# A change to a kernel

A Trainium2 kernel in raw Bass. Each change is traced through the code before it is run; then its result is given, and at the end why.

## The inputs

From the reference program:

~~~python
kernel_name = 'mk_cond_seq_d2_seqx_r4_2eda0f'
~~~

The reference program's inputs, by name, type and shape:

~~~text
x: float32 [128, 64, 256]
itok_B_0_2: int32 [128]
itok_B_0_15: int32 [128]
L0_cond_w1_nr: float32 [256, 256]
L0_cond_b1_nr: float32 [256]
L0_cond_w2_nr: float32 [256, 256]
L0_cond_b2_nr: float32 [256]
L0_cond_w1_tsr: float32 [256, 256]
L0_cond_b1_tsr: float32 [256]
L0_cond_w2_tsr: float32 [256, 256]
L0_cond_b2_tsr: float32 [256]
L0_cond_w1_sr: float32 [256, 512]
L0_cond_b1_sr: float32 [512]
L0_cond_w2_sr: float32 [512, 256]
L0_cond_b2_sr: float32 [256]
L0_cond_w3_sr: float32 [256, 256]
L0_cond_b3_sr: float32 [256]
L0_cond_gamma: float32 [256]
L0_cond_beta: float32 [256]
L1_cond_down_W: float32 [64, 256]
L1_cond_down_b: float32 [64]
L1_cond_up_W: float32 [256, 64]
L1_cond_up_b: float32 [256]
L1_cond_expert_W: float32 [16, 64, 64]
L1_cond_expert_b: float32 [16, 64]
L1_cond_domain_emb: float32 [16, 64]
L1_cond_ln_gamma: float32 [256]
L1_cond_ln_beta: float32 [256]
~~~

## The kernel

This version passes the check below.

~~~python
from contextlib import ExitStack
import concourse.bass as bass
from concourse import mybir
ALU = mybir.AluOpType
ACT = mybir.ActivationFunctionType
F32 = mybir.dt.float32
F32R = mybir.dt.float32r
I32 = mybir.dt.int32
U32 = mybir.dt.uint32
ET = mybir.EngineType
NB = 128
TOK = 64
D = 256
A = 64
E = 16
NV = E + 2
G = 4
NG = 35
NGMIN = 32
NS = NG * G
EPS = 1e-5
XB = 21
C_LTRI = 0
C_IOTA = 128
C_IOTA4 = C_IOTA + NS
C_ADD8 = C_IOTA4 + 4
C_B = C_ADD8 + 8
C_B2 = C_B + 1
C_ROWS = C_B2 + 1
C_END = C_ROWS + NS
V_B1 = 0
V_B2 = 8
V_B2SR = 14
V_G1 = 16
V_BE1 = 18
V_DB = 20
V_END = 21
W1OFF = {0: (0, 256), 1: (512, 256), 2: (1024, 512)}
SR = 2
LATE = 31
W1SEQ = (2, 0, 1)
PE_ORDER = [('L1', -1), ('XP0', -2), ('XP1', -2), ('HP1', -2), ('HP0', -2), ('L2', -1), ('EX0', -4), ('HT', -3), ('EX1', -4),
            ('T', 1)]
ACT_ORDER = [('Gf', -1), ('AB0', -2), ('AB1', -2), ('Th', 1), ('Gsr', 0), ('G2', -3), ('F', -5), ('TH', -2)]
DVE_ORDER = [('C0', -1), ('E1', -1), ('C1', -1), ('Hf', 0), ('BM0', -3), ('X21', -3), ('B2', -4), ('Tl', 2), ('D2', -4),
             ('Hsr', 1), ('Zl', -2), ('BM1', -3), ('BN1', 0), ('BN0', 0), ('AM', -3), ('AG', 0), ('X20', -2),
             ('E2', -3)]
POOL_ORDER = [('O', -4), ('R2', -2), ('R1', 1), ('S', 1)]
def routed_experts_kernel(nc, x, cd, cst, ident, vec, w1, w2t, w2, dn, we, upx, be, rows, out):
    with ExitStack() as ctx:
        def sb(name, shape, dt):
            return ctx.enter_context(nc.sbuf_tensor("sb_" + name, shape, dt))
        def sem(name):
            return ctx.enter_context(nc.semaphore(name))
        psT, psH0, psH1, psY0, psY1, psZ, psU0, psU1 = [
            ctx.enter_context(nc.psum_tensor("ps_" + n, [128, 512], F32))
            for n in ("T", "H0", "H1", "Y0", "Y1", "Z", "U0", "U1")]
        psH = (psH0, psH1)
        psY = (psY0, psY1)
        psU = (psU0, psU1)
        cds = sb("cd", [NB, 2], I32)
        csts = sb("cst", [128, C_END], F32)
        idn = sb("idn", [128, 128], F32)
        ones = sb("ones", [128, 128], F32)
        msk = sb("msk", [128, 8], I32)
        clsf = sb("clsf", [128, 1], F32)
        ohlt = sb("ohlt", [128, 8], F32)
        ai = sb("ai", [128, 8], I32)
        am = sb("am", [128, 8], I32)
        posj = sb("posj", [128, 8], F32)
        pos = sb("pos", [128, 1], F32)
        Vm = sb("Vm", [128, 5], F32)
        Msel = sb("Msel", [128, NS], F32)
        ri = sb("ri", [5, NS], I32)
        gi = sb("gi", [5, 36], I32)
        vecs = sb("vec", [128, V_END], F32)
        w1h = sb("w1h", [128, 2048], F32R)
        w1l = sb("w1l", [128, 2048], F32R)
        wt = sb("wt", [128, 4, 2, 2, D + A], F32R)
        l2h = sb("l2h", [128, 4, D], F32R)
        l2l = sb("l2l", [128, 4, D], F32R)
        b1t = sb("b1t", [128, 5, 4], F32)
        b2t = sb("b2t", [128, 4, 2], F32)
        dns = sb("dn", [128, 2, 2 * A], F32)
        g1 = sb("g1", [128, 2, A], F32)
        gc = sb("gc", [128, 2, A], F32)
        xtab = sb("xtab", [128, 2, D], F32R)
        cb = sb("cb", [128, 1], F32)
        upxs = sb("upx", [A + 2, D], F32)
        bes = sb("be", [A, 2 * E], F32)
        bcol = sb("bcol", [A + 2, NV], F32)
        ch = sb("ch", [NV, D], F32R)
        cl = sb("cl", [NV, D], F32R)
        utab = sb("utab", [128, NV, 2, D], F32R)
        rws = sb("rows", [128, 3, D], F32)
        nhalf = sb("nhalf", [128, 2], F32)
        tmp = sb("tmp", [128, 2], F32)
        xb = sb("xb", [128, XB, 2, D], F32)
        w1r = xb[:, 4:8, :, :].rearrange("p a b c -> p (a b c)")
        w2r = xb[:, 8:13, :, :].rearrange("p a b c -> p (a b) c")
        w2ts = xb[:, 13:16, :, :]
        wes = xb[0:A, 16:21, :, :].rearrange("p a b c -> p (a b c)")[:, 0:NV * 2 * A].rearrange(
            "p (a b) -> p a b", a=NV)
        xh = sb("xh", [128, 3, 2, D], F32R)
        xl = sb("xl", [128, 3, 2, D], F32R)
        hh = sb("hh", [128, 2, 2, D], F32R)
        hl = sb("hl", [128, 2, 2, D], F32R)
        h1h = sb("h1h", [128, 4, D], F32R)
        h1l = sb("h1l", [128, 4, D], F32R)
        st1 = sb("st1", [128, 2, 2, 6], F32)
        mv1 = sb("mv1", [128, 2, 2, 2], F32)
        ve1 = sb("ve1", [128, 2, 2], F32)
        rs1 = sb("rs1", [128, 3, 2], F32)
        t1 = sb("t1", [128, 3, 2, D], F32)
        ab = sb("ab", [128, 2, 2, 2 * A], F32)
        ss = sb("ss", [128, 2, 2, A], F32)
        th = sb("th", [128, 2, 2, 2, A], F32)
        p2 = sb("p2", [128, 2, 2, 3, A], F32R)
        p1 = sb("p1", [128, 2, 2, 3, A], F32R)
        x2 = sb("x2", [128, 2, 2, D], F32)
        st2 = sb("st2", [128, 2, 2, 6], F32)
        mv2 = sb("mv2", [128, 2, 2, 2], F32)
        ve2 = sb("ve2", [128, 2, 2], F32)
        rs2 = sb("rs2", [128, 2, 2], F32)
        nb2 = sb("nb2", [128, 2, 2], F32)
        zf = sb("zf", [128, 2, 2, D], F32)
        of = sb("of", [128, 2, 2, D], F32)
        s_cd, s_cst, s_idn, s_vec, s_dn, s_we, s_up, s_be, s_rw, s_w2t, s_w2, s_l2, s_c = [
            sem("ld_" + n) for n in "cd cst idn vec dn we up be rw w2t w2 l2 c".split()]
        s_w1 = [sem(f"ld_w1_{k}") for k in range(3)]
        s_x = [sem(f"ld_x{k}") for k in range(XB)]
        s_o = [sem(f"st_o{k}") for k in range(2)]
        done = {n: sem("d_" + n) for n in (
            "msk clsf ohlt vcol var rank ai am pos msel rows route ones nhalf zero "
            "b1p b2t g1 gm gc cb b1t w2g w1h0 w1h1 w1h2 w1l0 w1l1 w1l2 wth wtl xtab xlo w2gh w2gl "
            "l2h l2l bcol cps chi clo crow").split()}
        uP, uA, uV = [sem("u" + n) for n in "PAV"]
        pT, pL, pX, pZ, aT, aS, aG, aH, aZ, aF, vT, vS, vH, vE, vZ, vF, vB, qS, qR, qM, qO, q2 = [
            sem(n) for n in "pT pL pX pZ aT aS aG aH aZ aF vT vS vH vE vZ vF vB qS qR qM qO q2".split()]
        pY, pU, aB, vN, vA, vC, vX, vM, vW, vD, vO = [
            [sem(f"{n}{t}") for t in range(2)] for n in "pY pU aB vN vA vC vX vM vW vD vO".split()]
        block = ctx.enter_context(nc.Block())
        reason = "computed on the chip from comparisons, always in range"
        class Regs:
            def __init__(self, eng, et):
                self.eng, self.et, self.quads, self.flags, self.routed = eng, et, {}, {}, False
            def load(self, ap, lo, hi):
                if not self.routed:
                    self.routed = True
                    self.eng.wait_ge(done["route"], 1)
                _, v = nc.values_load_multi_w_load_instructions(
                    ap, engines=[self.et], min_val=lo, max_val=hi,
                    skip_runtime_bounds_check_because=reason)
                return v
            def cls(self, g):
                q = g // 4
                if q not in self.quads:
                    self.quads.pop(q - 3, None)
                    self.quads[q] = self.load(gi[2:3, 4 * q:4 * q + 4], 0, 3)
                return self.quads[q][g % 4]
            def live(self, g):
                if not self.flags:
                    v = self.load(gi[4:5, NGMIN:NGMIN + 4], 0, 1)
                    for k in range(NG - NGMIN):
                        self.flags[NGMIN + k] = v[k]
                return self.flags[g]
        def run(eng, regs, g, fn):
            if g < 0 or g >= NG:
                return
            regs.cls(g)
            if g >= NGMIN:
                with eng.If(regs.live(g) != 0):
                    fn(g)
            else:
                fn(g)
        def steps(eng, regs, order, stages, after):
            lags = [lag for _, lag in order]
            for it in range(-max(lags), NG - min(lags)):
                for name, lag in order:
                    g = it + lag
                    run(eng, regs, g, stages[name])
                    for fn in after.get((name, g), ()):
                        fn()
        def both(stages, **fns):
            for name, fn in fns.items():
                for t in range(2):
                    stages[f"{name}{t}"] = lambda g, fn=fn, t=t: fn(g, t)
            return stages
        @block.sync
        def _(sp):
            regs = Regs(sp, ET.SP)
            sp.dma_start(cds[:], cd[:]).then_inc(s_cd, 16)
            sp.dma_start(csts[:], cst[:]).then_inc(s_cst, 16)
            for k in W1SEQ:
                o, n = W1OFF[k]
                sp.dma_start(w1r[:, o:o + 2 * n], w1[:, o:o + 2 * n]).then_inc(s_w1[k], 16)
            def load(g):
                if g >= XB:
                    sp.wait_ge(pT, g - XB + 1)
                elif g == 4:
                    sp.wait_ge(done["b1p"], 1)
                    for k in range(3):
                        sp.wait_ge(done[f"w1l{k}"], 1)
                elif g == 8:
                    sp.wait_ge(done["wtl"], 1)
                    sp.wait_ge(done["l2l"], 1)
                elif g == 13:
                    sp.wait_ge(done["w2g"], 1)
                elif g == 16:
                    sp.wait_ge(uP, NV // 2)
                v = regs.load(ri[0:1, 4 * g:4 * g + 4], 0, NB - 1)
                for j in range(G):
                    sp.dma_start(xb[TOK * (j % 2):TOK * (j % 2) + TOK, g % XB, j // 2, :],
                                 x[bass.ds(v[j], 1), :, :].rearrange("a t d -> (a t) d")).then_inc(s_x[g % XB], 16)
            def store(g):
                if g < LATE:
                    sp.wait_ge(qO, g + 1)
                v = regs.load(ri[1:2, 4 * g:4 * g + 4], 0, NB + NS - 1)
                for j in range(G):
                    if g >= LATE and j % 2 == 0:
                        sp.wait_ge(vO[j // 2], g - LATE + 1)
                    sp.dma_start(out[bass.ds(v[j], 1), :, :].rearrange("a t d -> (a t) d"),
                                 of[TOK * (j % 2):TOK * (j % 2) + TOK, g % 2, j // 2, :]).then_inc(s_o[g % 2], 16)
            def last(g):
                sp.wait_ge(s_o[g % 2], 64 * (g // 2 + 1))
            run(sp, regs, 0, load)
            sp.dma_start(w2r[:, 6:10, :], w2[:, 6:10, :]).then_inc(s_l2, 16)
            run(sp, regs, 1, load)
            sp.dma_start(w2r[:, 0:6, :], w2[:, 0:6, :]).then_inc(s_w2, 16)
            sp.dma_start(w2ts, w2t[:].rearrange("p (a b c) -> p a b c", a=3, b=2)).then_inc(s_w2t, 16)
            for g in range(2, XB):
                run(sp, regs, g, load)
            for g in range(NG):
                run(sp, regs, g, store)
                run(sp, regs, XB + g, load)
            for g in range(NGMIN - 2, NG):
                run(sp, regs, g, last)
        @block.tensor
        def _(pe):
            regs = Regs(pe, ET.PE)
            doms = {}
            def w1ap(t, c, kc, m):
                o, n = W1OFF[c]
                return t[:, o + kc * n + 128 * m:o + kc * n + 128 * m + 128]
            pe.wait_ge(s_cst, 16)
            pe.wait_ge(done["ones"], 1)
            pe.wait_ge(done["ohlt"], 1)
            pe.matmul(psY0[:, 0:4], csts[:, C_LTRI:C_LTRI + 128], ohlt[:, 0:4], start=True, stop=True)
            pe.matmul(psY0[:, 4:8], ones[:], ohlt[:, 0:4], start=True, stop=True).then_inc(done["rank"], 1)
            pe.wait_ge(done["vcol"], 1)
            pe.wait_ge(done["var"], 1)
            pe.wait_ge(done["msel"], 1)
            pe.matmul(psY1[0:5, 0:NS], Vm[:], Msel[:], start=True, stop=True).then_inc(done["rows"], 1)
            pe.wait_ge(s_vec, 16)
            pe.wait_ge(s_dn, 16)
            for kc in range(2):
                pe.matmul(psU1[:, 0:1], dns[:, kc, :], vecs[:, V_BE1 + kc:V_BE1 + kc + 1],
                          start=(kc == 0), stop=(kc == 1))
            pe.wait_ge(done["g1"], 1)
            for kc in range(2):
                last = pe.matmul(psU1[:, 64:128], ones[:], g1[:, kc, :], start=(kc == 0), stop=(kc == 1))
            last.then_inc(done["gm"], 1)
            def prep_b():
                for c in W1SEQ:
                    pe.wait_ge(s_w1[c], 16)
                    for m in range(W1OFF[c][1] // 128):
                        col = 2 * c + m
                        for kc in range(2):
                            last = pe.matmul(psT[:, col:col + 1], w1ap(w1r, c, kc, m),
                                             vecs[:, V_B2 + 2 * c + kc:V_B2 + 2 * c + kc + 1],
                                             start=(kc == 0), stop=(kc == 1))
                last.then_inc(done["b1p"], 1)
            def prep_w2g():
                pe.wait_ge(done["gc"], 1)
                pe.wait_ge(done["cb"], 1)
                pe.wait_ge(s_w2t, 16)
                for c in range(3):
                    for m in range(2):
                        for kc in range(2):
                            last = pe.matmul(psU1[:, 128 + 64 * (2 * c + m):192 + 64 * (2 * c + m)],
                                             w2ts[:, c, kc, 128 * m:128 * m + 128], gc[:, kc, :],
                                             start=(kc == 0), stop=(kc == 1))
                last.then_inc(done["w2g"], 1)
            def prep_u(k):
                ps = psU0 if k % 2 == 0 else psZ
                if k == 0:
                    pe.wait_ge(s_we, 16)
                    pe.wait_ge(s_up, 16)
                if k >= 2:
                    pe.wait_ge(uV, k - 1)
                if k < NV // 2:
                    for i in range(2):
                        last = pe.matmul(ps[:, 256 * i:256 * i + 256], wes[:, 2 * k + i, :], upxs[0:A, :],
                                         start=True, stop=True)
                    last.then_inc(uP, 1)
                else:
                    pe.wait_ge(done["bcol"], 1)
                    pe.matmul(ps[0:NV, 0:D], bcol[:], upxs[:], start=True, stop=True).then_inc(done["cps"], 1)
            def T(g):
                if g == 0:
                    pe.wait_ge(s_idn, 16)
                    pe.wait_ge(done["b1t"], 1)
                if g < T_OF_XP or g >= NGMIN:
                    pe.wait_ge(s_x[g % XB], 64 * (g // XB + 1))
                pe.wait_ge(vT, g)
                for kc in range(2):
                    for t in range(2):
                        last = pe.transpose(psT[:, 256 * kc + 128 * t:256 * kc + 128 * t + 128],
                                            xb[:, g % XB, t, 128 * kc:128 * kc + 128], idn[:])
                last.then_inc(pT, 1)
            def l1chunk(g, c, bank, j, m, inc, wait=None):
                o = psH[bank][:, 256 * j:256 * j + 256]
                if wait:
                    pe.wait_ge(*wait)
                k = 0
                for kc in range(2):
                    for wa, xa in ((w1h, xh), (w1l, xh), (w1h, xl)):
                        last = pe.matmul(o, w1ap(wa, c, kc, m), xa[:, g % 3, kc, :], start=(k == 0), stop=(k == 5))
                        k += 1
                if inc:
                    last.then_inc(pL, inc)
            def L1(g):
                if g == 0:
                    for k in range(3):
                        pe.wait_ge(done[f"w1l{k}"], 1)
                c = regs.cls(g)
                with pe.If(c == SR):
                    l1chunk(g, SR, g % 2, 0, 0, 0, (vT, g + 1))
                    l1chunk(g, SR, g % 2, 1, 1, 1)
                    l1chunk(g, SR, 1 - g % 2, 0, 2, 0, (vH, g))
                    l1chunk(g, SR, 1 - g % 2, 1, 3, 1)
                with pe.Else():
                    with pe.If(c == 1):
                        l1chunk(g, 1, g % 2, 0, 0, 0, (vT, g + 1))
                        l1chunk(g, 1, g % 2, 1, 1, 3)
                    with pe.Else():
                        l1chunk(g, 0, g % 2, 0, 0, 0, (vT, g + 1))
                        l1chunk(g, 0, g % 2, 1, 1, 3)
            def L2(g):
                with pe.If(regs.cls(g) == SR):
                    pe.wait_ge(done["l2l"], 1)
                    pe.wait_ge(vS, 2 * g + 2)
                    for m in range(2):
                        k = 0
                        for kc in range(4):
                            for wa, ha in ((l2h, h1h), (l2l, h1h), (l2h, h1l)):
                                last = pe.matmul(psH[g % 2][:, 256 * m:256 * m + 256],
                                                 wa[:, kc, 128 * m:128 * m + 128],
                                                 ha[:, kc, :], start=(k == 0), stop=(k == 11))
                                k += 1
                    last.then_inc(pL, 1)
            T_OF_XP, EX_OF_XP = 3, -2
            tabs = []
            def on_xp(g, t):
                waits = [(aB[t], g)] if g else [(done["xlo"], 1)]
                h = g + T_OF_XP
                if h < NGMIN and t == 0:
                    waits.append((s_x[h % XB], 64 * (h // XB + 1)))
                if t == 1:
                    waits.append((vH, g + 1))
                return waits
            def XP(g, t):
                yt = psY[t][:, 0:2 * D].rearrange("p (a b) -> p a b", a=2)
                waits = on_xp(g, t)
                if t == 0 and g + EX_OF_XP >= 0 and g < NGMIN:
                    h = g + EX_OF_XP
                    tabs[:] = regs.load(ri[3:4, 4 * h:4 * h + 4], 0, NV - 1)
                for kc in range(2):
                    o = yt[:, :, 0:128] if kc == 0 else psY[t][:, 128:384]
                    for xa in (xh, xl):
                        if waits:
                            pe.wait_ge(*waits.pop(0))
                        last = pe.matmul(o, xa[:, g % 3, kc, 128 * t:128 * t + 128], xtab[:, kc, :],
                                         start=(kc == 0 and xa is xh), stop=False, skip_group_check=True)
                last.then_inc(pX, 1)
            def HP(g, t):
                if g == 0:
                    pe.wait_ge(done["wtl"], 1)
                    pe.wait_ge(done["w2gl"], 1)
                    pe.wait_ge(done["zero"], 6)
                c = regs.cls(g)
                k = 0
                for kc in range(2):
                    for ha, i in ((hh, 1), (hh, 0), (hl, 0)):
                        if k == 2 and t == 0 and 1 <= g + EX_OF_XP and g < NGMIN:
                            pe.wait_ge(vX[0], g + EX_OF_XP)
                        if k == 5 and t == 0 and 0 <= g + EX_OF_XP and g < NGMIN:
                            pe.wait_ge(vZ, g + EX_OF_XP + 1)
                        last = pe.matmul(psY[t][:, 0:D + A], ha[:, g % 2, kc, 128 * t:128 * t + 128],
                                         wt[:, bass.ds(c, 1), i, kc, :], start=False, stop=(k == 5),
                                         skip_group_check=True)
                        k += 1
                last.then_inc(pY[t], 1)
            def HT(g):
                pe.wait_ge(aH, 2 * g + 2)
                if g == 0:
                    pe.wait_ge(done["clo"], 1)
                for t in range(2):
                    last = pe.transpose(psZ[:, 128 * t:128 * t + 128],
                                        th[:, g % 2, t, :, :].rearrange("p a b -> p (a b)"), idn[:])
                    if t == 0 and 1 <= g - 1 < NGMIN + EX_OF_XP and g < NGMIN:
                        pe.wait_ge(vX[1], g - 1)
                last.then_inc(pZ, 1)
            def EX(g, t):
                if g == 0:
                    pe.wait_ge(s_c, 16 * 4)
                    pe.wait_ge(done["w2gl"], 1)
                if g - EX_OF_XP < NGMIN:
                    v = tabs[2 * t:2 * t + 2]
                    if t == 1 and g + 1 >= NGMIN:
                        pe.wait_ge(vX[t], g)
                else:
                    v = regs.load(ri[3:4, 4 * g + 2 * t:4 * g + 2 * t + 2], 0, NV - 1)
                    pe.wait_ge(vX[t], g)
                    pe.wait_ge(vZ, g + 1)
                for h in range(2):
                    for i, pa in ((0, p2), (1, p1)):
                        last = pe.matmul(psU[t][:, 0:D],
                                         pa[:, g % 2, t, :, :].rearrange("p a b -> p (a b)")[:, 64 * h:64 * h + 128],
                                         utab[:, bass.ds(v[h], 1), i, :],
                                         start=(h == 0 and i == 0), stop=(h == 1 and i == 1))
                last.then_inc(pU[t], 1)
            stages = both({"L1": L1, "T": T, "L2": L2, "HT": HT}, XP=XP, HP=HP, EX=EX)
            prep_u(0)
            prep_u(1)
            prep_b()
            after = {("L1", 0): [lambda: prep_u(2), lambda: prep_u(3), prep_w2g],
                     ("L2", 0): [lambda: prep_u(4), lambda: prep_u(5)],
                     ("L1", 1): [lambda: prep_u(6), lambda: prep_u(7)],
                     ("HP0", 0): [lambda: prep_u(8), lambda: prep_u(9)]}
            steps(pe, regs, PE_ORDER, stages, after)
        @block.scalar
        def _(act):
            regs = Regs(act, ET.Activation)
            act.dma_start(idn[:], ident[:]).then_inc(s_idn, 16)
            act.dma_start(vecs[:], vec[:]).then_inc(s_vec, 16)
            act.wait_ge(done["nhalf"], 1)
            act.activation(tmp[:], nhalf[:], ACT.Gelu)
            for k in W1SEQ:
                o, n = W1OFF[k]
                act.wait_ge(s_w1[k], 16)
                act.activation(w1h[:, o:o + 2 * n], w1r[:, o:o + 2 * n], ACT.Copy).then_inc(done[f"w1h{k}"], 1)
            def Th(g):
                act.wait_ge(pT, g + 1)
                if g >= 3:
                    act.wait_ge(pX, 2 * g - 4)
                c = regs.cls(g)
                for kc in range(2):
                    last = act.activation(xh[:, g % 3, kc, :], psT[:, 256 * kc:256 * kc + 256], ACT.Identity,
                                          bias=b2t[:, bass.ds(c, 1), kc:kc + 1].rearrange("p a b -> p (a b)"))
                last.then_inc(aT, 1)
            def gelu(o, ps, bias):
                act.activation(o, ps, ACT.Gelu, bias=bias)
                return act.activation(ps, ps, ACT.Gelu, bias=bias)
            def Gsr(g):
                with act.If(regs.cls(g) == SR):
                    for i in range(2):
                        bank = psH[(g + i) % 2]
                        act.wait_ge(pL, 3 * g + 1 + i)
                        for j in range(2):
                            m = 2 * i + j
                            last = gelu(h1h[:, m, :], bank[:, 256 * j:256 * j + 256], b1t[:, 4, m:m + 1])
                        last.then_inc(aS, 1)
                with act.Else():
                    act.sem_inc(aS, 2)
            def Gf(g):
                if g >= 2:
                    for t in range(2):
                        act.wait_ge(pY[t], g - 1)
                act.wait_ge(pL, 3 * g + 3)
                c = regs.cls(g)
                for m in range(2):
                    last = gelu(hh[:, g % 2, m, :], psH[g % 2][:, 256 * m:256 * m + 256],
                                b1t[:, bass.ds(c, 1), m:m + 1].rearrange("p a b -> p (a b)"))
                last.then_inc(aG, 1)
            def AB(g, t):
                act.wait_ge(vC[t], g + 1)
                if g >= 2:
                    act.wait_ge(qS, g - 1)
                act.activation(ab[:, g % 2, t, :], psY[t][:, D:D + 2 * A], ACT.Copy).then_inc(aB[t], 1)
            def TH(g):
                act.wait_ge(qR, g + 1)
                act.wait_ge(qS, g + 1)
                if g >= 2:
                    act.wait_ge(pZ, g - 1)
                for t in range(2):
                    act.activation(th[:, g % 2, t, :, :], ss[:, g % 2, t, None, :].to_broadcast([128, 2, A]), ACT.Copy,
                                   scale=rs1[:, g % 3, t:t + 1]).then_inc(aH, 1)
            def G2(g):
                act.wait_ge(pZ, g + 1)
                if g >= 2:
                    for t in range(2):
                        act.wait_ge(pU[t], g - 1)
                zv = psZ[:, 0:256].rearrange("p (t h c) -> p t h c", t=2, h=2)
                act.activation(p2[:, g % 2, :, 0::2, :], zv, ACT.Gelu, bias=cb[:])
                act.activation(zv, zv, ACT.Gelu, bias=cb[:]).then_inc(aZ, 1)
            def F(g):
                if g >= LATE:
                    return
                act.wait_ge(vB, g + 1)
                if g >= 2:
                    act.wait_ge(q2, g - 1)
                for t in range(2):
                    last = act.activation(zf[:, g % 2, t, :], x2[:, g % 2, t, :], ACT.Identity,
                                          scale=rs2[:, g % 2, t:t + 1], bias=nb2[:, g % 2, t:t + 1])
                last.then_inc(aF, 1)
            def prep_x():
                act.wait_ge(s_idn, 16)
                act.wait_ge(done["gc"], 1)
                for kc in range(2):
                    act.activation(xtab[:, kc, 0:128], idn[:], ACT.Copy)
                act.activation(xtab[:, :, 128:192], gc[:], ACT.Copy).then_inc(done["xtab"], 1)
            def prep_w():
                act.wait_ge(s_w2, 16)
                act.activation(wt[:, 0:3, 0, :, 0:D], w2r[:, 0:6, :].rearrange("p (a b) c -> p a b c", a=3),
                               ACT.Copy).then_inc(done["wth"], 1)
            def prep_l2():
                act.wait_ge(s_l2, 16)
                act.activation(l2h[:], w2r[:, 6:10, :], ACT.Copy).then_inc(done["l2h"], 1)
            def prep_g():
                act.wait_ge(done["w2g"], 1)
                act.activation(wt[:, 0:3, 0, :, D:D + A],
                               psU1[:, 128:512].rearrange("p (a b c) -> p a b c", a=3, b=2),
                               ACT.Copy).then_inc(done["w2gh"], 1)
            def prep_u(k):
                ps = psU0 if k % 2 == 0 else psZ
                if k < NV // 2:
                    act.wait_ge(uP, k + 1)
                    act.activation(utab[:, 2 * k:2 * k + 2, 0, :], ps[:].rearrange("p (a b) -> p a b", a=2),
                                   ACT.Copy).then_inc(uA, 1)
                else:
                    act.wait_ge(done["cps"], 1)
                    act.activation(ch[:], ps[0:NV, 0:D], ACT.Copy).then_inc(done["chi"], 1)
            stages = both({"TH": TH, "Gsr": Gsr, "Th": Th, "G2": G2, "Gf": Gf, "F": F}, AB=AB)
            prep_x()
            prep_u(0)
            prep_u(1)
            after = {("Th", 0): [prep_l2],
                     ("Gsr", 0): [lambda: prep_u(2), lambda: prep_u(3), prep_w, prep_g],
                     ("Gf", 0): [lambda: prep_u(4), lambda: prep_u(5)],
                     ("Gsr", 1): [lambda: prep_u(6), lambda: prep_u(7), lambda: prep_u(8), lambda: prep_u(9)]}
            steps(act, regs, ACT_ORDER, stages, after)
        @block.vector
        def _(dve):
            regs = Regs(dve, ET.DVE)
            def mark(ins, name):
                ins.then_inc(done[name], 1)
            dve.memset(msk[:, 0:4], -1)
            mark(dve.memset(msk[:, 4:8], -4), "msk")
            mark(dve.memset(ones[:], 1.0), "ones")
            mark(dve.memset(nhalf[:], -0.5), "nhalf")
            dve.memset(Vm[:, 4:5], 1.0)
            dve.memset(b1t[:, 3, 0:2], 0.0)
            dve.memset(b2t[:, 3, :], 0.0)
            dve.memset(gi[:, 35:36], 0)
            dve.wait_ge(s_cd, 16)
            dve.wait_ge(s_cst, 16)
            mark(dve.tensor_scalar(clsf[:], cds[:, 0:1].bitcast(U32), 3.0, None, ALU.min), "clsf")
            mark(dve.tensor_scalar(posj[:, 0:1], cds[:, 1:2], -1.0, float(E), ALU.max, ALU.min), "vcol")
            dve.wait_ge(done["clsf"], 1)
            dve.tensor_scalar(ohlt[:, 4:8], csts[:, C_IOTA4:C_IOTA4 + 4], clsf[:], None, ALU.is_gt)
            mark(dve.tensor_scalar(ohlt[:, 0:4], csts[:, C_IOTA4:C_IOTA4 + 4], clsf[:], None, ALU.is_equal), "ohlt")
            dve.tensor_copy(Vm[:, 2:3], clsf[:])
            dve.tensor_copy(Vm[:, 0:1], csts[:, C_B:C_B + 1])
            dve.wait_ge(done["vcol"], 1)
            mark(dve.tensor_scalar(Vm[:, 3:4], posj[:, 0:1], 1.0, None, ALU.add), "var")
            dve.wait_ge(done["rank"], 1)
            mark(dve.tensor_tensor(ai[:], psY0[:, 0:8], csts[:, C_ADD8:C_ADD8 + 8], ALU.add), "ai")
            dve.wait_ge(done["ai"], 1)
            dve.wait_ge(done["msk"], 1)
            mark(dve.tensor_tensor(am[:], ai[:], msk[:], ALU.bitwise_and), "am")
            dve.wait_ge(done["am"], 1)
            dve.wait_ge(done["ohlt"], 1)
            mark(dve.scalar_tensor_tensor(out=posj[:], in0=am[:], scalar=0.0, in1=ohlt[:],
                                          op0=ALU.add, op1=ALU.mult, accum_out=pos[:]), "pos")
            dve.wait_ge(done["pos"], 1)
            dve.tensor_scalar(Vm[:, 1:2], csts[:, C_B2:C_B2 + 1], pos[:], None, ALU.subtract)
            mark(dve.tensor_scalar(Msel[:], csts[:, C_IOTA:C_IOTA + NS], pos[:], None, ALU.is_equal), "msel")
            dve.wait_ge(done["rows"], 1)
            dve.tensor_tensor(ri[:], psY1[0:5, 0:NS], csts[0:5, C_ROWS:C_ROWS + NS], ALU.add)
            mark(dve.tensor_copy(gi[:, 0:35], psY1[0:5, 0:NS:4]), "route")
            dve.wait_ge(s_vec, 16)
            mark(dve.tensor_copy(b2t[:, 0:3, :], vecs[:, V_B2:V_B2 + 6].rearrange("p (a b) -> p a b", a=3)), "b2t")
            dve.wait_ge(s_dn, 16)
            for kc in range(2):
                last = dve.tensor_scalar(g1[:, kc, :], dns[:, kc, 0:A], vecs[:, V_G1 + kc:V_G1 + kc + 1], None, ALU.mult)
            mark(last, "g1")
            def prep_w1(k):
                o, n = W1OFF[k]
                dve.wait_ge(done[f"w1h{k}"], 1)
                mark(dve.tensor_tensor(w1l[:, o:o + 2 * n], w1r[:, o:o + 2 * n], w1h[:, o:o + 2 * n].bitcast(F32),
                                       ALU.subtract), f"w1l{k}")
            def prep_b():
                dve.tensor_copy(b1t[:, 2, 0:2], vecs[:, V_B2SR:V_B2SR + 2])
                dve.wait_ge(done["b1p"], 1)
                dve.tensor_tensor(b1t[:, 0:2, 0:2], vecs[:, V_B1:V_B1 + 4].rearrange("p (a b) -> p a b", a=2),
                                  psT[:, 0:4].rearrange("p (a b) -> p a b", a=2), ALU.subtract)
                mark(dve.tensor_tensor(b1t[:, 4, :], vecs[:, V_B1 + 4:V_B1 + 8], psT[:, 4:8], ALU.subtract), "b1t")
            def prep_c():
                dve.wait_ge(done["gm"], 1)
                dve.wait_ge(done["g1"], 1)
                for kc in range(2):
                    last = dve.scalar_tensor_tensor(out=gc[:, kc, :], in0=psU1[:, 64:128], scalar=-1.0 / D,
                                                    in1=g1[:, kc, :], op0=ALU.mult, op1=ALU.add)
                mark(last, "gc")
                mark(dve.tensor_tensor(cb[:], psU1[:, 0:1], vecs[:, V_DB:V_DB + 1], ALU.add), "cb")
            def Tl(g):
                dve.wait_ge(aT, g + 1)
                c = regs.cls(g)
                for kc in range(2):
                    last = dve.scalar_tensor_tensor(
                        out=xl[:, g % 3, kc, :], in0=psT[:, 256 * kc:256 * kc + 256],
                        scalar=b2t[:, bass.ds(c, 1), kc:kc + 1].rearrange("p a b -> p (a b)"),
                        in1=xh[:, g % 3, kc, :].bitcast(F32), op0=ALU.add, op1=ALU.subtract)
                last.then_inc(vT, 1)
            def hsplit(o, ps, h):
                return dve.tensor_tensor(o, ps, h.bitcast(F32), ALU.subtract)
            def Hsr(g):
                with dve.If(regs.cls(g) == SR):
                    for i in range(2):
                        dve.wait_ge(aS, 2 * g + 1 + i)
                        hsplit(h1l[:, 2 * i:2 * i + 2, :], psH[(g + i) % 2][:].rearrange("p (a b) -> p a b", a=2),
                               h1h[:, 2 * i:2 * i + 2, :]).then_inc(vS, 1)
                with dve.Else():
                    dve.sem_inc(vS, 2)
            def Hf(g):
                dve.wait_ge(aG, g + 1)
                hsplit(hl[:, g % 2, :, :], psH[g % 2][:].rearrange("p (a b) -> p a b", a=2),
                       hh[:, g % 2, :, :]).then_inc(vH, 1)
            def BN(g, t):
                if g == 0:
                    dve.wait_ge(s_rw, 16)
                dve.wait_ge(pY[t], g + 1)
                dve.bn_stats(st1[:, g % 2, t, :], psY[t][:, 0:D]).then_inc(vN[t], 1)
            def AG(g):
                for t in range(2):
                    dve.wait_ge(vN[t], g + 1)
                    dve.bn_aggr(mv1[:, g % 2, t, :], st1[:, g % 2, t, :]).then_inc(vA[t], 1)
            def E1(g):
                for t in range(2):
                    dve.wait_ge(vA[t], g + 1)
                dve.tensor_scalar(ve1[:, g % 2, :], mv1[:, g % 2, :, 1], EPS, None, ALU.add).then_inc(vE, 1)
            def C(g, t):
                dve.wait_ge(vA[t], g + 1)
                if g >= 3:
                    dve.wait_ge(vX[t], g - 2)
                dve.scalar_tensor_tensor(out=t1[:, g % 3, t, :], in0=psY[t][:, 0:D],
                                         scalar=mv1[:, g % 2, t, 0:1], in1=rws[:, 0, :],
                                         op0=ALU.subtract, op1=ALU.mult).then_inc(vC[t], 1)
            def Zl(g):
                dve.wait_ge(aZ, g + 1)
                dve.tensor_tensor(p1[0:A, g % 2, :, 0::2, :],
                                  psZ[0:A, 0:256].rearrange("p (t h c) -> p t h c", t=2, h=2),
                                  p2[0:A, g % 2, :, 0::2, :].bitcast(F32), ALU.subtract).then_inc(vZ, 1)
            def X2(g, t):
                dve.wait_ge(pU[t], g + 1)
                dve.wait_ge(vC[t], g + 1)
                dve.wait_ge(qR, g + 1)
                if 2 <= g < LATE + 2:
                    dve.wait_ge(aF, g - 1)
                dve.scalar_tensor_tensor(out=x2[:, g % 2, t, :], in0=t1[:, g % 3, t, :],
                                         scalar=rs1[:, g % 3, t:t + 1], in1=psU[t][:, 0:D],
                                         op0=ALU.mult, op1=ALU.add).then_inc(vX[t], 1)
            def BM(g, t):
                dve.wait_ge(vX[t], g + 1)
                dve.bn_stats(st2[:, g % 2, t, :], x2[:, g % 2, t, :]).then_inc(vM[t], 1)
            def AM(g):
                for t in range(2):
                    dve.wait_ge(vM[t], g + 1)
                    dve.bn_aggr(mv2[:, g % 2, t, :], st2[:, g % 2, t, :]).then_inc(vW[t], 1)
            def E2(g):
                for t in range(2):
                    dve.wait_ge(vW[t], g + 1)
                dve.tensor_scalar(ve2[:, g % 2, :], mv2[:, g % 2, :, 1], EPS, None, ALU.add).then_inc(vF, 1)
            def B2(g):
                if g >= LATE:
                    return
                dve.wait_ge(qM, g + 1)
                dve.scalar_tensor_tensor(out=nb2[:, g % 2, :], in0=mv2[:, g % 2, :, 0], scalar=-1.0,
                                         in1=rs2[:, g % 2, :], op0=ALU.mult, op1=ALU.mult).then_inc(vB, 1)
            def D2(g):
                if g < LATE:
                    return
                dve.wait_ge(qM, g + 1)
                if g < LATE + 2:
                    dve.wait_ge(q2, g - 1)
                for t in range(2):
                    dve.scalar_tensor_tensor(out=zf[:, g % 2, t, :], in0=x2[:, g % 2, t, :],
                                             scalar=mv2[:, g % 2, t, 0:1], in1=rws[:, 1, :],
                                             op0=ALU.subtract, op1=ALU.mult).then_inc(vD[t], 1)
                dve.wait_ge(s_o[g % 2], 64 * (g // 2))
                for t in range(2):
                    dve.wait_ge(vD[t], g - LATE + 1)
                    dve.scalar_tensor_tensor(out=of[:, g % 2, t, :], in0=zf[:, g % 2, t, :],
                                             scalar=rs2[:, g % 2, t:t + 1], in1=rws[:, 2, :],
                                             op0=ALU.mult, op1=ALU.add).then_inc(vO[t], 1)
            def prep_x():
                dve.wait_ge(done["xtab"], 1)
                mark(dve.tensor_tensor(xtab[:, :, 192:256], gc[:], xtab[:, :, 128:192].bitcast(F32), ALU.subtract),
                     "xlo")
            def prep_w():
                dve.wait_ge(done["wth"], 1)
                for c in range(3):
                    last = dve.tensor_tensor(wt[:, c, 1, :, 0:D], w2r[:, 2 * c:2 * c + 2, :],
                                             wt[:, c, 0, :, 0:D].bitcast(F32), ALU.subtract)
                mark(last, "wtl")
                dve.wait_ge(s_be, 16)
                dve.memset(bcol[A:A + 2, :], 1.0)
                dve.tensor_copy(bcol[0:A, 0:1], bes[:, E:E + 1])
                dve.tensor_copy(bcol[0:A, NV - 1:NV], bes[:, 2 * E - 1:2 * E])
                mark(dve.tensor_tensor(bcol[0:A, 1:E + 1], bes[:, 0:E], bes[:, E:2 * E], ALU.add), "bcol")
            def prep_g():
                dve.wait_ge(done["w2gh"], 1)
                for c in range(3):
                    last = dve.tensor_tensor(wt[:, c, 1, :, D:D + A],
                                             psU1[:, 128 + 128 * c:256 + 128 * c].rearrange("p (a b) -> p a b", a=2),
                                             wt[:, c, 0, :, D:D + A].bitcast(F32), ALU.subtract)
                mark(last, "w2gl")
            def prep_u(k):
                ps = psU0 if k % 2 == 0 else psZ
                if k < NV // 2:
                    dve.wait_ge(uA, k + 1)
                    dve.tensor_tensor(utab[A:128, 2 * k:2 * k + 2, 0, :],
                                      ps[A:128, :].rearrange("p (a b) -> p a b", a=2),
                                      utab[A:128, 2 * k:2 * k + 2, 0, :].bitcast(F32), ALU.subtract).then_inc(uV, 1)
                else:
                    dve.wait_ge(done["chi"], 1)
                    mark(dve.tensor_tensor(cl[:], ps[0:NV, 0:D], ch[:].bitcast(F32), ALU.subtract), "clo")
            stages = both({"Hf": Hf, "Hsr": Hsr, "Tl": Tl, "Zl": Zl, "AG": AG, "E1": E1, "AM": AM, "E2": E2, "B2": B2, "D2": D2},
                          BN=BN, C=C, X2=X2, BM=BM)
            prep_w1(W1SEQ[0])
            prep_c()
            prep_w1(W1SEQ[1])
            prep_w1(W1SEQ[2])
            prep_x()
            prep_u(0)
            prep_u(1)
            prep_b()
            after = {("Hsr", 0): [lambda: prep_u(2), lambda: prep_u(3), prep_w, prep_g],
                     ("Hf", 0): [lambda: prep_u(4), lambda: prep_u(5)],
                     ("Hsr", 1): [lambda: prep_u(6), lambda: prep_u(7), lambda: prep_u(8), lambda: prep_u(9)]}
            steps(dve, regs, DVE_ORDER, stages, after)
        @block.gpsimd
        def _(pool):
            regs = Regs(pool, ET.Pool)
            pool.dma_start(dns[:], dn[:].rearrange("p (a b) -> p a b", a=2)).then_inc(s_dn, 16)
            pool.dma_start(wes[:], we[:].rearrange("p (a b) -> p a b", a=NV)).then_inc(s_we, 16)
            pool.dma_start(upxs[:], upx[:]).then_inc(s_up, 16)
            pool.dma_start(bes[:], be[:]).then_inc(s_be, 16)
            pool.dma_start(rws[:].rearrange("p a b -> p (a b)"),
                           rows[:].rearrange("a b -> (a b)")[None, :].to_broadcast([128, 3 * D])).then_inc(s_rw, 16)
            n = 0
            fills = [(p1[:], 0.0), (p2[:], 0.0), (wt[:, 3, :, :, :], 0.0), (utab[A:128, :, 1, :], 0.0)]
            fills += [(p1[r:r + 1, :, :, 0::2, :], 1.0) for r in (A, A + 32)]
            for dst, val in fills:
                if n:
                    pool.wait_ge(done["zero"], n)
                pool.memset(dst.bitcast(F32), val).then_inc(done["zero"], 1)
                n += 1
            pool.wait_ge(done["zero"], n)
            pool.wait_ge(done["l2h"], 1)
            pool.tensor_tensor(l2l[:], w2r[:, 6:10, :], l2h[:].bitcast(F32), ALU.subtract).then_inc(done["l2l"], 1)
            def copy_u(a, b):
                pool.wait_ge(uA, b)
                pool.dma_start(utab[0:A, 2 * a:2 * b, 1, :], utab[0:A, 2 * a:2 * b, 0, :]).then_inc(s_c, 16)
            def copy_c():
                pool.wait_ge(done["clo"], 1)
                pool.dma_start(utab[A:A + 1, :, 1, :], ch[:]).then_inc(s_c, 16)
                pool.dma_start(utab[A + 32:A + 33, :, 1, :], cl[:]).then_inc(s_c, 16)
            pool.wait_ge(done["nhalf"], 1)
            def S(g):
                for t in range(2):
                    pool.wait_ge(aB[t], g + 1)
                if g >= 2:
                    pool.wait_ge(aH, 2 * g - 2)
                pool.tensor_tensor(ss[:, g % 2, :, :], ab[:, g % 2, :, 0:A], ab[:, g % 2, :, A:2 * A],
                                   ALU.add).then_inc(qS, 1)
            def R1(g):
                pool.wait_ge(vE, g + 1)
                pool.tensor_tensor(rs1[:, g % 3, :], ve1[:, g % 2, :], nhalf[:], ALU.pow).then_inc(qR, 1)
            def R2(g):
                pool.wait_ge(vF, g + 1)
                pool.tensor_tensor(rs2[:, g % 2, :], ve2[:, g % 2, :], nhalf[:], ALU.pow).then_inc(qM, 1)
            def O(g):
                if g >= LATE:
                    return
                pool.wait_ge(aF, g + 1)
                if g >= 2:
                    pool.wait_ge(s_o[g % 2], 64 * (g // 2))
                bc = [128, 2, D]
                pool.tensor_tensor(of[:, g % 2, :, :], zf[:, g % 2, :, :], rws[:, 1, None, :].to_broadcast(bc),
                                   ALU.mult).then_inc(q2, 1)
                pool.wait_ge(q2, g + 1)
                pool.tensor_tensor(of[:, g % 2, :, :], of[:, g % 2, :, :], rws[:, 2, None, :].to_broadcast(bc),
                                   ALU.add).then_inc(qO, 1)
            copy_u(0, 4)
            copy_u(4, 9)
            copy_c()
            steps(pool, regs, POOL_ORDER, {"S": S, "R1": R1, "R2": R2, "O": O}, {})
def _layout(inputs):
    import numpy as np
    def get(n):
        return np.asarray(inputs[n])
    def chunks(w):
        return np.concatenate(list(w.reshape(-1, 128, w.shape[1])), axis=1)
    a = {}
    a["x"] = get("x")
    a["cd"] = np.stack([get("itok_B_0_2"), get("itok_B_0_15")], axis=1)
    cst = np.zeros((128, C_END), np.float32)
    i = np.arange(128)
    cst[:, C_LTRI:C_LTRI + 128] = i[:, None] < i[None, :]
    cst[:, C_IOTA:C_IOTA + NS] = np.arange(NS)
    cst[:, C_IOTA4:C_IOTA4 + 4] = np.arange(4)
    cst[:, C_ADD8 + 4:C_ADD8 + 8] = G - 1
    cst[:, C_B] = i
    cst[:, C_B2] = i - NB
    cst[1, C_ROWS:C_ROWS + NS] = NB + np.arange(NS)
    a["cst"] = cst
    a["ident"] = np.eye(128, dtype=np.float32)
    def cols(n):
        return get(n).reshape(-1, 128).T
    a["vec"] = np.concatenate(
        [cols("L0_cond_b1_nr"), cols("L0_cond_b1_tsr"), cols("L0_cond_b1_sr"),
         cols("L0_cond_b2_nr"), cols("L0_cond_b2_tsr"), cols("L0_cond_b3_sr"), cols("L0_cond_b2_sr"),
         cols("L0_cond_gamma"), cols("L0_cond_beta"),
         np.concatenate([get("L1_cond_down_b")] * 2)[:, None]], axis=1)
    a["w1"] = np.concatenate([chunks(get("L0_cond_w1_" + n)) for n in ("nr", "tsr", "sr")], axis=1)
    last = [get("L0_cond_w2_nr"), get("L0_cond_w2_tsr"), get("L0_cond_w3_sr")]
    a["w2t"] = np.concatenate([chunks(w.T) for w in last], axis=1)
    a["w2"] = np.concatenate([chunks(w) for w in last + [get("L0_cond_w2_sr")]], axis=1).reshape(128, 10, D)
    dn = get("L1_cond_down_W").T
    a["dn"] = chunks(np.concatenate([dn, dn], axis=1))
    we = get("L1_cond_expert_W").transpose(1, 0, 2)
    one = np.eye(A, dtype=np.float32)[:, None, :]
    we = np.concatenate([one, we, one], axis=1)
    a["we"] = np.concatenate([we, we], axis=2).reshape(A, NV * 2 * A)
    a["upx"] = np.concatenate([get("L1_cond_up_W").T, get("L1_cond_up_b")[None], get("L0_cond_beta")[None]], axis=0)
    a["be"] = np.concatenate([get("L1_cond_expert_b").T, get("L1_cond_domain_emb").T], axis=1)
    a["rows"] = np.stack([get("L0_cond_gamma"), get("L1_cond_ln_gamma"), get("L1_cond_ln_beta")], axis=0)
    return {k: np.ascontiguousarray(v) for k, v in a.items()}
_ORDER = ["x", "cd", "cst", "ident", "vec", "w1", "w2t", "w2", "dn", "we", "upx", "be", "rows"]
def kernel(**inputs):
    import concourse.bacc as _bacc
    from concourse import mybir as _mybir
    from concourse.bass_utils import run_bass_kernel_spmd as _run
    nc = _bacc.Bacc("TRN2", target_bir_lowering=False, num_devices=1)
    arrays = {"in_" + k: v for k, v in _layout(inputs).items()}
    args = [nc.dram_tensor("in_" + n, arrays["in_" + n].shape, _mybir.dt.from_np(arrays["in_" + n].dtype),
                           kind="ExternalInput").ap() for n in _ORDER]
    out = nc.dram_tensor("out", (NB + NS, TOK, D), F32, kind="ExternalOutput").ap()
    routed_experts_kernel(nc, *args, out)
    r = _run(nc, [arrays], core_ids=[0])
    return r.results[0]["out"][:NB]
~~~

## The check

Each version is built for the chip and then run in the instruction-level simulator with its race detector on. The run must end, and the outputs must be finite and agree with the reference within bounds. A version can fail by a data race, a semaphore race, a deadlock, NaN or inf, wrong values, a read of memory that it has not written, or a refusal by the build. The simulator fills memory that was never written with NaN and refuses most reads of bytes that still belong to an earlier tile. The race detector takes semaphore waits and drains, with what follows from them, as order. Queue order serves between TensorE's matmuls and transposes, except in the row-tile case below; on another engine it does not order a compute instruction's write after an earlier compute instruction's read, whatever the distance. It also counts as data races, when nothing orders them, two engines on one PSUM bank and 32-partition quadrant, reads included; two matmuls from different row tiles of one tiling mode into one bank and quadrant; and two Pool instructions in which different Q7 cores both read or both write the same 16 partitions, the cores being counted from each operand's start partition. A wait on an engine's compute instruction covers its earlier compute instructions. Most reads of SBUF or PSUM bytes last written under another tensor's name are refused, padding included.

## Change 1, to the kernel above

~~~diff
--- before.py
+++ after.py
@@ -37,6 +37,7 @@
 V_END = 21
 W1OFF = {0: (0, 256), 1: (512, 256), 2: (1024, 512)}
 SR = 2
+AHEAD = 27
 LATE = 31
 W1SEQ = (2, 0, 1)
 PE_ORDER = [('L1', -1), ('XP0', -2), ('XP1', -2), ('HP1', -2), ('HP0', -2), ('L2', -1), ('EX0', -4), ('HT', -3), ('EX1', -4),
@@ -228,11 +229,11 @@
             run(sp, regs, 1, load)
             sp.dma_start(w2r[:, 0:6, :], w2[:, 0:6, :]).then_inc(s_w2, 16)
             sp.dma_start(w2ts, w2t[:].rearrange("p (a b c) -> p a b c", a=3, b=2)).then_inc(s_w2t, 16)
-            for g in range(2, XB):
+            for g in range(2, AHEAD):
                 run(sp, regs, g, load)
             for g in range(NG):
                 run(sp, regs, g, store)
-                run(sp, regs, XB + g, load)
+                run(sp, regs, AHEAD + g, load)
             for g in range(NGMIN - 2, NG):
                 run(sp, regs, g, last)
         @block.tensor
@@ -337,18 +338,33 @@
                         l1chunk(g, 0, g % 2, 0, 0, 0, (vT, g + 1))
                         l1chunk(g, 0, g % 2, 1, 1, 3)
             def L2(g):
+                h = g - 1
+                wait = (vZ, h + EX_OF_XP + 1) if 0 <= h + EX_OF_XP and g < NGMIN else None
                 with pe.If(regs.cls(g) == SR):
+                    if 0 <= h and g < NGMIN:
+                        hp_last(h)
                     pe.wait_ge(done["l2l"], 1)
                     pe.wait_ge(vS, 2 * g + 2)
                     for m in range(2):
                         k = 0
                         for kc in range(4):
                             for wa, ha in ((l2h, h1h), (l2l, h1h), (l2h, h1l)):
+                                if m == 1 and k == 11 and wait:
+                                    pe.wait_ge(*wait)
                                 last = pe.matmul(psH[g % 2][:, 256 * m:256 * m + 256],
                                                  wa[:, kc, 128 * m:128 * m + 128],
                                                  ha[:, kc, :], start=(k == 0), stop=(k == 11))
                                 k += 1
                     last.then_inc(pL, 1)
+                if 0 <= h and g < NGMIN:
+                    with pe.Else():
+                        hp_last(h, wait)
+            def hp_last(g, wait=None):
+                if wait:
+                    pe.wait_ge(*wait)
+                c = regs.cls(g)
+                pe.matmul(psY[0][:, 0:D + A], hl[:, g % 2, 1, 0:128], wt[:, bass.ds(c, 1), 0, 1, :], start=False,
+                          stop=True, skip_group_check=True).then_inc(pY[0], 1)
             T_OF_XP, EX_OF_XP = 3, -2
             tabs = []
             def on_xp(g, t):
@@ -384,8 +400,8 @@
                     for ha, i in ((hh, 1), (hh, 0), (hl, 0)):
                         if k == 2 and t == 0 and 1 <= g + EX_OF_XP and g < NGMIN:
                             pe.wait_ge(vX[0], g + EX_OF_XP)
-                        if k == 5 and t == 0 and 0 <= g + EX_OF_XP and g < NGMIN:
-                            pe.wait_ge(vZ, g + EX_OF_XP + 1)
+                        if k == 5 and t == 0 and g + 1 < NGMIN:
+                            return
                         last = pe.matmul(psY[t][:, 0:D + A], ha[:, g % 2, kc, 128 * t:128 * t + 128],
                                          wt[:, bass.ds(c, 1), i, kc, :], start=False, stop=(k == 5),
                                          skip_group_check=True)
@@ -412,6 +428,7 @@
                 else:
                     v = regs.load(ri[3:4, 4 * g + 2 * t:4 * g + 2 * t + 2], 0, NV - 1)
                     pe.wait_ge(vX[t], g)
+                if g - EX_OF_XP + 1 >= NGMIN:
                     pe.wait_ge(vZ, g + 1)
                 for h in range(2):
                     for i, pa in ((0, p2), (1, p1)):
~~~

### Trace

1. Hunks in order.
 - Constant `AHEAD = 27`; `XB` stays 21.
 - SP: preload loop becomes `range(2, AHEAD)`, steady load becomes `AHEAD + g`. Touches `xb`, `s_x`, `pT`, `s_o`, the SP register quads.
 - PE `L2(g)`: in the SR branch `hp_last(g-1)` goes first, and a `vZ` wait stands before the last matmul. A new `Else` calls `hp_last(h, wait)`. Touches `psY0`, `pY[0]`, `psH`, `pL`.
 - PE `HP(g,0)`: returns at `k == 5` for `g + 1 < NGMIN`; its `vZ` wait is gone.
 - PE `EX`: the `vZ` wait moves out of the `else` and covers `g - EX_OF_XP + 1 >= NGMIN`.

2. SP coverage. Loads 0, 1, then 2..26, then 27+g for g = 0..7 give 27..34. `run` returns at `g >= NG`, so each group is loaded exactly once. `g >= XB` is tested first, so loads 21..26 take `sp.wait_ge(pT, g - XB + 1)`, that is 1..6. Load 27 waits for 7 and load 34 for 14. Slot g%21 is rewritten only after `T(g-21)` has read it.

3. `s_x` reuse. Load 21 adds 64 to `s_x[0]`. The earlier wait (64) is by `T(0)`, whose completion gives `pT >= 1`, which load 21 awaits. For slot 5, the wait is in `XP(2,0)` before `T(5)` on the PE, and load 26 waits `pT >= 6`. The two fills are ordered by that same wait.

4. Can the early loads starve the stores? `store(0)` now sits behind load 26, hence behind `T(5)`, issued at PE iteration 4. Output back pressure: `O(2)` waits `s_o[0] >= 64`, from store 0. `F(4)` waits `q2 >= 3`, from `O(2)`, and stands at ACT iteration 9. `O(2)` stands at Pool iteration 6 and delays `R1(7)` and `S(7)`. `T(5)` needs `vT >= 5` (`Tl(4)`), and PE iteration 4 before it needs `HT(1)` and `EX(0)`, so at most `S(1)`/`TH(1)`. None is behind `O(2)`.

5. Middle trip. `store(g+1)` is behind load 27+g, which needs `T(g+6)`. `O(g+3)` needs that store and delays only `R1(g+8)`, `S(g+8)`. `T(g+6)` is at PE iteration g+5 with `HT(g+2)` and `EX(g+1)`, needing `S(g+2)` and no later Pool output. No cycle. In the other direction, load 27+g follows `store(g)`, while `T(27+g)` comes some 26 iterations on. Closed.

6. SP registers. `quads.pop(q - 3)` leaves {4,5,6} after load 26. Then come 0, 7 (pops 4), 1, 8 (pops 5), 2: {6,7,8,0,1,2}, six quads. The former order reached {6,7,8,0,1,2} at g = 11 too, with the same flags. The peak count is equal.

7. Is every deferred matmul issued once? `HP(g,0)` returns early for g = 0..30. `L2(g)` calls `hp_last(g-1)` for `0 <= h and g < NGMIN`, so g = 1..31, h = 0..30. `HP(31,0)` and later run k = 5 themselves. SR and Else exclude each other, so `pY[0]` receives one increment per group. In iteration it, `HP0(it-2)` is followed by `L2(it-1)`, h = it-2.

8. Operands. k = 5 is kc = 1, `(hl, 0)`, t = 0: `ha[:, g % 2, 1, 0:128]` and `wt[:, ds(c), 0, 1, :]`. `hp_last` has exactly these, output `psY[0][:, 0:D + A]` (320 fp32, one bank), `start=False`. Its c is `regs.cls(h)`, and that quad was held for `HP0(h)` one stage before. At most the later quad has been added and q-3 popped, so nothing is loaded inside a branch.

9. What comes between k = 4 and `hp_last`? For h = 0, `prep_u(8)` and `prep_u(9)` write `psU0` and `psZ`, other banks. For other h, nothing. The Trainium skill's PSUM page ties `first_mm` clearing to the one bank written, so the `psY0` bits survive. Matmuls complete in program order. Could `prep_u(8)` or `(9)` await something behind `pY[0] >= 1`? They need `uV` 7 and 8 and `bcol`. DVE drains these after `Hsr(1)`, before `BN0(0)`, and ACT after `Gsr(1)`, before `AB(0)`. No.

10. Readers and overwriters. `BN0(h)` waits `pY[0] >= h+1`, now reached only after k = 5. `Gf(g)` waits both `pY[t] >= g-1` before overwriting `hh`, and `Hf(g)` follows through `aG` before rewriting `hl`. `hl` is ready for `hp_last` because `XP1(h)` waited `vH >= h+1`. Closed.

11. The moved `vZ` wait. It protects `EX0(it-4)` reading `p1` and `p2`, and `HT(it-3)` overwriting `psZ`. `L2(it-1)`: h + EX_OF_XP + 1 = it-3. At it = 4, `L2(3)` waits `vZ >= 1`, then `EX0(0)` and `HT(1)`. At it = 32, `L2(31)` waits `vZ >= 29` for `EX(28)` and `HT(29)`. Both branches wait. At it = 33, `EX(29)` has 29+2+1 = 32, so it waits `vZ >= 30` itself, before `HT(30)`; it still takes `tabs` from `XP(31,0)`, and `HP(31,0)` waits `vX[0] >= 29`. Later EX wait as before. No trip is uncovered.

12. Does the SR branch need `vZ` earlier? Its matmuls write `psH[g%2]` and read `h1h`/`h1l`, guarded by `vS >= 2g+2`. `hp_last` touches `psY0` only. Neither touches `psZ` or `p1`.

13. Deadlock in the SR branch. `vS` comes from `Hsr(h+1)`, which on DVE stands before `BN0(h)`. Its predecessors `X21(h-3)` and `Tl(h+2)` need `EX1(h-3)` and `T(h+2)`, both from PE iteration h+1. `Gsr(h+1)` needs `pL` 3g+1 and 3g+2 from `L1(h+1)`, issued earlier in this iteration. `vZ >= h-1` is `Zl(h-2)`, directly after `Hsr(h+1)`, needing `G2(h-2)`, which stands after `Gsr(h+1)` and needs `HT(h-2)` of PE iteration h+1. None awaits the last L2 matmul's `pL` or this `pY[0]`. In the Else branch `Hsr` and `Gsr` just increment, so `Zl(h-2)` arrives likewise.

14. Deadlock at the end. `EX0(29)` at iteration 33 waits for `Zl(29)`, which stands after `Hsr(32)`. That needs at most `L1(32)`, earlier in iteration 33. `G2(29)` needs `HT(29)` from iteration 32. Closed.

15. Builder form. `Else` directly follows its `If` with only Python between; `EX_OF_XP` and `hp_last` are defined before `steps` calls them. A dynamic `wt` offset inside a branch is new for g < 32, but `HP` for g >= 32 already computes one under `If`. Whether an offset computed in one branch could be reused wrongly in the other is not shown by the printed lines.

16. Weighing. No fault is found. The riskiest new access is `HT(it-3)` overwriting `psZ` with `EX0` reading `p1` after the wait moved; it closes with `wait = (vZ, h + EX_OF_XP + 1)` in both branches and the widened wait in `EX` from 29 on. The SP reorder closes with the slack between `T(g+6)` and `O(g+3)`. A pass is forecast.

Verdict before the run: it passes the check (chance of passing: 91 in 100).

### Result

The version passed the check.

## Why change 1 passed

A near version failed with a data race:

~~~text
RaceCondition: Single-core race (core 0)
READ(sb_p2) without proper synchronization with prior op WRITE(sb_p2) which is Activation instruction #523, but this READ is only synchronized with Activation instructions through #522.
Prior Instruction I-12639 : ACT Activation wait:S[pU1]>=28 out=[dt.float32r@sb_p2_set+384:[[768, 128], [192, 2], [128, 2], [1, 64]]] in=[dt.float32@ps_Z_set:[[512, 128], [1, 256]], dt.float32@sb_cb_set:[[1, 128], [1, 1]], 1, 0] func=ActivationFunctionType.Gelu 
[cut]
~~~

From that version to this one:

~~~diff
--- before.py
+++ after.py
@@ -429,4 +429,5 @@
                     v = regs.load(ri[3:4, 4 * g + 2 * t:4 * g + 2 * t + 2], 0, NV - 1)
                     pe.wait_ge(vX[t], g)
+                if g - EX_OF_XP + 1 >= NGMIN:
                     pe.wait_ge(vZ, g + 1)
                 for h in range(2):
~~~

`EX` reads `p2` and `p1`, which `G2` and `Zl` write. Before the change, the wait on `vZ` stood in `HP(g, 0)` ahead of `EX`. Now `L2` carries it, but only for `g < NGMIN`. At PE iteration 32, `L2(31)` waits `vZ >= 29` for `EX(28)`. At iteration 33, `L2(32)` carries no `vZ` wait, and `HP(31, 0)` has lost its `vZ >= 30`. `EX(29)` is therefore the one trip that neither `L2` nor the old `else` covers, since that branch starts at g = 30.

The line `if g - EX_OF_XP + 1 >= NGMIN:` closes it: 29 + 2 + 1 = 32, so `EX(29)` waits `vZ >= 30`. `Zl(29)` gives that count only after `aZ >= 30`, which `G2(29)` raises on its second activation, after the one that writes `p2`.

The near version lacks exactly this line. Its message names a Gelu write to `sb_p2` at offset +384, which is slot 1, with `pU1>=28`. `G2` waits `pU[t] >= g - 1`, so g = 29. The reader is cut from the message; it is likely the first `p2` matmul of `EX0(29)`. The rule comes from the message: a read must be synchronized with the Activation instruction that wrote, and here it reached only #522, not #523.

The trace in hindsight. The forecast was right. Step 11 decided it: it found that `EX(29)` must wait `vZ >= 30` itself. Steps 13 and 14 showed that the moved waits close no cycle.

Step 5 is false in "`T(27+g)` comes some 26 iterations on". `T(27+g)` stands at PE iteration 26+g and `store(g)` follows `O(g)` at Pool iteration g+4, so the distance is about 22. Step 5 is also false in "delays only `R1(g+8)`, `S(g+8)`": `POOL_ORDER` puts `R2(g+5)` between `O(g+3)` and them. `R2(g+5)` feeds `B2(g+5)` at DVE iteration g+9, while `T(g+6)` needs `Tl(g+5)` of DVE iteration g+3. The conclusions there stand.

Step 15 left open whether an offset computed in one branch could be reused wrongly in the other. It rested on the builder's unseen behaviour; the pass settles it for this build in the simulator. A chip run is not run.

To carry over. When a wait moves from one stage to another that carries it under a different bound on g, recompute for each consumer trip near the bound which stage still waits, and with what count. Here a single trip, g = 29, fell between the two.
